# A change to a kernel

A Trainium2 kernel in raw Bass. Each change is traced through the code before it is run; then its result is given, and at the end why.

## The inputs

The reference program's inputs, by name, type and shape:

~~~text
L0_attn_x: float32 [8, 256, 128]
L0_attn_Wq: float32 [512, 128]
L0_attn_Wk: float32 [512, 128]
L0_attn_Wv: float32 [1024, 128]
L0_attn_Wg: float32 [1024, 128]
L0_attn_Wo: float32 [128, 1024]
L0_attn_gn_weight: float32 [1024]
L0_attn_gn_bias: float32 [1024]
L0_ffn_ln1_g: float32 [128]
L0_ffn_ln1_b: float32 [128]
L0_ffn_w_qkv: float32 [128, 384]
L0_ffn_b_qkv: float32 [384]
L0_ffn_w_o: float32 [128, 128]
L0_ffn_b_o: float32 [128]
L0_ffn_ln2_g: float32 [128]
L0_ffn_ln2_b: float32 [128]
L0_ffn_gate_w: float32 [128, 8]
L0_ffn_gate_b: float32 [8]
L0_ffn_W1: float32 [8, 128, 512]
L0_ffn_b1: float32 [8, 512]
L0_ffn_W2: float32 [8, 512, 128]
L0_ffn_b2: float32 [8, 128]
~~~

## The kernel

This version passes the check below. Parts that the changes do not touch are left out, as marked.

~~~python
from contextlib import ExitStack
import numpy as np
import concourse.bass as bass
from concourse import mybir
F32 = mybir.dt.float32
F32R = mybir.dt.float32r
U32 = mybir.dt.uint32
ALU = mybir.AluOpType
ACT = mybir.ActivationFunctionType
AX = mybir.AxisListType
P = 128
SEQ = 256
D = 128
CT = 4
CH = CT * P
CB = CH // SEQ
EPS = 1e-5
HA, DK = 16, 8
VW = 16
GA = 4
# ... lines 21 to 27 stand in the diff
PAGE0 = tuple(sum(PAGES[:i]) for i in range(len(PAGES) + 1))
TILES = PAGE0[-1]
XPAGES = (E - 1) * TT + TILES
WB1, WW2, WB2, WROW = FT * P, FT * P + FT, 2 * FT * P + FT, 2 * FT * P + FT + D
# ... lines 32 to 34 left out
        self.sem, self.per = sem, per
# ... lines 36 to 56 left out
    route = np.concatenate([np.arange(E), page_of, thr.reshape(-1), below.reshape(-1), np.arange(max(PAGES))]).astype(np.float32)
    copies = NT * P * np.arange(2)
    tok = np.arange(P)[:, None, None, None] + P * np.arange(NT) + 2 * copies[:, None, None] + copies[:, None]
# ... lines 60 to 89 left out
def build(nc, a, out):
    x_d = a["L0_attn_x"]
    NTOK = x_d.shape[0] * x_d.shape[1]
    NT = NTOK // P
    NCH = NTOK // CH
    ctx = ExitStack()
    scope = [ctx]
    with ctx:
        def sb(name, shape, dt=F32):
            return scope[0].enter_context(nc.sbuf_tensor(name, shape, dt))
# ... lines 100 to 109 left out
        ident = sb("ident", [P, P])
# ... lines 111 to 113 left out
        route = sb("route", [P, 2 * E + E * TT + E * E + max(PAGES)])
        tok = sb("tok", [P, 2, 2, NT], U32)
        sums = sb("sums", [P, 2, P])
        rw = sb("rw", [P, 8, P])
        rwh = sb("rwh", [P, 16, P], F32R)
# ... lines 119 to 125 stand in the diff
        st = sb("st", [P, CT, 6])
        mv = sb("mv", [P, 2, CT, 2])
        r1 = sb("r1", [P, 2, CT])
        r12 = sb("r12", [P, 2, CT])
        z = sb("z", [P, CT, D])
        rows = sb("rows", [P, 2, 2, CT, DW])
        picked = ExitStack()
# ... lines 133 to 140 stand in the diff
        xt = sb("xt", [P, 8, DW])
        osb = sb("osb", [P, 8, D])
        gw = sb("gw", [P, 2, NT])
        oh8 = sb("oh8", [P, 2, CT, E])
        taken = sb("taken", [P, CT, E])
        cum = sb("cum", [P, NT + 1, E])
# ... lines 147 to 149 left out
        lim = sb("lim", [1, E])
        over = sb("over", [1, E, TT + 1])
        last_page = sb("last_page", [1, E])
        fresh = sb("fresh", [1, E])
        before = sb("before", [1, E, E])
        first = sb("first", [1, E])
        used = sb("used", [1, E])
        nxt = sb("nxt", [1, E])
# ... lines 158 to 164 stand in the diff
        pidx = sb("pidx", [1, TILES], U32)
        moe_only = ExitStack()
        scope[0] = moe_only
        wpack = sb("wpack", [P, E, WROW])
        moe_only.close()
        scope[0] = ctx
# ... lines 171 to 177 left out
        ffn_only = ExitStack()
        scope[0] = ffn_only
        xn = sb("xn", [P, 2, CT, D])
# ... lines 181 to 191 stand in the diff
        x1 = sb("x1", [P, CT, D])
# ... lines 193 to 206 stand in the diff
        on = sb("on", [P, 2, SEQ])
        sg1 = sb("sg1", [P, HR, SEQ])
        zh = sb("zh", [P, SEQ], F32R)
        zl = sb("zl", [P, SEQ], F32R)
        th = sb("th", [P, 2, 2 * SEQ])
# ... lines 212 to 214 left out
        ps = ctx.enter_context(nc.psum_tensor("ps", [P, 8, 512], F32))
        xs_d = nc.dram_tensor("xs", [XPAGES * P, DW], U32, kind="Internal").ap()
        os_d = nc.dram_tensor("os", [4 * NTOK + XPAGES * P, D], F32, kind="Internal").ap()
        ld = {k: ctx.enter_context(nc.semaphore("ld_" + k)) for k in ("x0", "x", "w", "late", "moe", "rwin", "r", "blank")}
        zeroed = sg("zeroed", 0)
        rw_high = sg("rw_high", 0)
        rw_low = sg("rw_low", 0)
        bob = sg("bob", 0)
# ... lines 223 to 230 stand in the diff
            xTp=TILES, xT=TILES, ws=TILES, zps=TILES, hid=FT * TILES, outp=TILES, osb=TILES).items()}
        scattered = [sg("scattered%d" % i, 16 * 2 * CT) for i in range(2)]
        xl = [sg("xl%d" % i, 0) for i in range(8)]
        xo = [sg("xo%d" % i, 0) for i in range(8)]
        gathered = [sg("gat%d" % i, 16) for i in range(8)]
        r = {k: sg("r_" + k, v) for k, v in dict(
            stat=8, rstd=1, z=4, chain_z=1).items()}
# ... lines 238 to 242 left out
        passed = ctx.enter_context(nc.semaphore("passed"))
# ... lines 244 to 247 left out
        c_thr = route[0:1, 2 * E:2 * E + E * TT].rearrange("p (e i) -> p e i", i=TT)
        c_below = route[0:1, 2 * E + E * TT:2 * E + E * TT + E * E].rearrange("p (e k) -> p e k", k=E)
# ... lines 250 to 259 left out
        def opens(n):
            return n % NCH == 0
        def closes(n):
            return n % NCH == NCH - 1
# ... lines 264 to 278 left out
        def x_part(c, t):
            return x_flat[:, (c * CT + t) * D:(c * CT + t + 1) * D]
        def score_banks(u):
# ... lines 282 to 288 stand in the diff
            return {(2, 6): n - 2, (3, 0): n - 2, (3, 7): n - 1}.get((n % NCH, s))
        RANKED_AT = 64
        def rank_bank(n):
            return ps[:, 5, RANKED_AT:RANKED_AT + (CT + 1) * E]
        AT = {piece: t for t, piece in enumerate(("out_t", "merged", "attended", "rows2", "head2", "logits", "route", "ranks", "table"))}
# ... lines 294 to 325 left out
        def wait_earlier(e, sig, n, k):
            if sig(n, k) > 0:
                e.wait_ge(sig.sem, sig(n, k))
# ... lines 329 to 413 left out
        class PoolFfn:
# ... lines 415 to 424 left out
                e.wait_ge(f["stat"].sem, f["stat"](n, 8))
# ... lines 426 to 444 left out
                e.tensor_tensor(r12[:, b, :], r1[:, b, :], ln_t[:, 4, :], ALU.mult).then_inc(f["rstd"].sem, 1)
            @staticmethod
            def rstd(e, n):
                e.wait_ge(f["stat2"].sem, f["stat2"](n, 8))
# ... lines 449 to 452 left out
                e.tensor_tensor(r2[:], ln_t[:, 5, :], mhalf[:], ALU.pow).then_inc(f["rstd2"].sem, 1)
            @staticmethod
            def head(e, n):
                if n == 0:
                    e.wait_ge(ld["w"], 16 * NLD_W)
                else:
                    e.wait_ge(m["osb"].sem, TILES)
                PoolFfn.selections(e, n // NCH)
                PoolFfn.pre(e, n + 1)
            @staticmethod
            def steps(e, n):
# ... lines 464 to 470 stand in the diff
                if not opens(n):
# ... lines 472 to 479 stand in the diff
                if n == 0:
                    e.wait_ge(ld["blank"], 16)
                e.wait_ge(m["sidx"].sem, m["sidx"](n, 1))
                for i in range(CT):
                    for k in range(2):
                        e.indirect_dma_start(xs_d, bass.IndirectOffsetOnAxis(ap=sidx[:, n % 2, k, i:i + 1], axis=0),
                                             rows[:, n % 2, k, i, :].bitcast(U32), None).then_inc(scattered[n % 2].sem, 16)
            @staticmethod
# ... lines 488 to 494 stand in the diff
                PoolFfn.rstd(e, rnd * NCH + NCH - 1)
# ... lines 496 to 501 stand in the diff
        class PoolRet:
            @staticmethod
            def norm(e, c):
                e.wait_ge(r["stat"].sem, r["stat"](c, 8))
                e.sem_inc(passed)
# ... lines 507 to 509 left out
                e.tensor_tensor(r1[:, 0, :], ln_t[:, 0, :], mhalf[:], ALU.pow).then_inc(r["rstd"].sem, 1)
            @staticmethod
            def piece(e, s, c, bb, p):
                if p in SIN:
                    b, i = divmod(SIN.index(p), 2)
                    part = qkr[b][:, bb, 2 * i:2 * i + 2, :]
# ... lines 516 to 553 left out
        def norm_stats(e, n, src, s_, m_, sig):
            for t in range(CT):
                e.bn_stats(s_[:, t, :], src(t)).then_inc(sig.sem, 1)
            for t in range(CT):
                e.wait_ge(sig.sem, sig(n, t + 1))
                e.sem_inc(passed)
                e.bn_aggr(m_[:, t, :], s_[:, t, :]).then_inc(sig.sem, 1)
# ... lines 561 to 566 stand in the diff
                e.wait_ge(f["stat"].sem, f["stat"](n, 8))
                e.wait_ge(f["rstd"].sem, f["rstd"](n, 1))
                for t in range(CT):
                    e.tensor_scalar(z[:, t, :], x_part(n % NCH, t), mv[:, n % 2, t, 0:1], r12[:, n % 2, t:t + 1], ALU.subtract, ALU.mult).then_inc(f["z"].sem, 1)
            @staticmethod
            def pre(e, n):
# ... lines 573 to 582 stand in the diff
                                       ALU.add, ALU.subtract).then_inc(f["low"].sem, 1)
            @staticmethod
# ... lines 585 to 591 stand in the diff
                                rec[:, s % 2, :, :].unsqueeze(3).broadcast_to([P, 2, 4, DK]), ALU.mult).then_inc(f["o_tm"].sem, 1)
            @staticmethod
            def biggest(e, n, s, pr):
                e.wait_ge(f["s_ps"].sem, f["s_ps"](n, 2 * s + pr + 1))
                e.tensor_reduce(msp[:, s % 2, :, 64 * pr + AUG:64 * pr + AUG + 33:32].rearrange("p q j -> p j q"),
                                ps[:, score_banks(2 * s + pr), :].rearrange("p j (q k) -> p j q k", q=2), AX.X, ALU.max, negate=True).then_inc(f["smax"].sem, 1)
            @staticmethod
            def attended(e, n):
                x1c = x1[:].rearrange("p t d -> p (t d)")
                bank = 4 if closes(n) else 5
                e.wait_ge(f["x1p"].sem, f["x1p"](n, 1))
                e.wait_ge(f["xnb"].sem, f["xnb"](n, 1))
                e.tensor_tensor(x1c, ps[:, bank, :], xn[:, n % 2, :, :].rearrange("p t d -> p (t d)"), ALU.add).then_inc(f["x1"].sem, 1)
            @staticmethod
            def stats2(e, n):
                e.wait_ge(f["x1"].sem, f["x1"](n, 1))
                norm_stats(e, n, lambda t: x1[:, t, :], st2, mv2, f["stat2"])
            @staticmethod
            def rows2(e, n):
                e.wait_ge(f["stat2"].sem, f["stat2"](n, 8))
                e.wait_ge(f["rstd2"].sem, f["rstd2"](n, 1))
                if n >= 2:
                    scatter_done(e, n - 2)
                for t in range(CT):
                    e.tensor_scalar(rows[:, n % 2, :, t, 0:D], x1[:, t, :].unsqueeze(1).broadcast_to([P, 2, D]), mv2[:, t, 0:1], r2[:, t:t + 1],
                                    ALU.subtract, ALU.mult).then_inc(f["z2"].sem, 1)
# ... lines 618 to 624 stand in the diff
                e.scalar_tensor_tensor(xc, x1[:].rearrange("p t d -> p (t d)"), 0.5, xc, ALU.mult, ALU.add).then_inc(f["half"].sem, 1)
            @staticmethod
            def head(e, n):
# ... lines 628 to 647 left out
            def steps(e, n):
                old = None if opens(n) else n - 1
                new = None if closes(n) else n + 1
                at = chain(n)
                for s in range(8):
                    bb, g = divmod(s, GA)
                    ahead, behind, known = following(n, s), preceding(n, s), ranked(n, s)
                    e.wait_ge(f["mTp"].sem, f["mTp"](n, s + 1))
# ... lines 656 to 661 stand in the diff
                        DveFfn.low_part(e, new, 0)
                    if s == K and new is not None:
                        DveFfn.low_part(e, new, 1)
                    if known is not None:
                        e.wait_ge(m["rankp"].sem, m["rankp"](known, 1))
                    if s == at["logits"] and old is not None:
# ... lines 668 to 683 stand in the diff
                        DveFfn.rows(e, n + 2)
                    if s == at["attended"] and old is not None:
                        DveFfn.stats2(e, old)
                    if s == at["rows2"] and old is not None:
                        DveFfn.rows2(e, old)
                    if s == at["halved"] and old is not None:
                        DveFfn.halved(e, old)
                    if s == at["logits"] and old is not None:
# ... lines 692 to 701 stand in the diff
                    DveFfn.weigh(e, n, 7)
                if t == AT["attended"]:
                    DveFfn.attended(e, n)
# ... lines 705 to 712 stand in the diff
                if t == AT["route"]:
                    DveFfn.route(e, n)
                if t == AT["ranks"]:
# ... lines 716 to 723 stand in the diff
                e.wait_ge(rw_high.sem, s + 1)
                e.tensor_tensor(rwl[:, 2 * s:2 * s + 2, :], rw_in[:, 2 * s:2 * s + 2, :], rwh[:, 2 * s:2 * s + 2, :].bitcast(F32), ALU.subtract).then_inc(rw_low.sem, 1)
            @staticmethod
            def logits(e, n):
                if n == 0:
                    e.wait_ge(ld["late"], 16 * NLD_LATE)
                e.wait_ge(f["lgp"].sem, f["lgp"](n, 1))
                e.tensor_tensor(lg[:], ps[:, 4 if closes(n) else 5, 0:CT * E].rearrange("p (t x) -> p t x", x=E), gb_bc[:].unsqueeze(1).broadcast_to([P, CT, E]), ALU.add).then_inc(f["lg"].sem, 1)
            @staticmethod
            def choose(e, n):
                e.wait_ge(f["lg"].sem, f["lg"](n, 1))
                e.sem_inc(passed)
                for t in range(CT):
                    e.max(top[:, t, :], lg[:, t, :]).then_inc(f["top"].sem, 1)
                e.wait_ge(f["top"].sem, f["top"](n, 4))
                e.tensor_tensor(dv[:], top[:, :, 1], top[:, :, 0], ALU.subtract).then_inc(f["dv"].sem, 1)
                for t in range(CT):
                    e.max_index(tix[:, t, :], top[:, t, :], lg[:, t, :]).then_inc(f["tix"].sem, 1)
                e.wait_ge(f["tix"].sem, f["tix"](n, 4))
                e.tensor_copy(tif[:], tix[:, :, 0:2]).then_inc(f["dv"].sem, 1)
            @staticmethod
            def route(e, n):
                c = n % NCH
                mine = slice(CT * c, CT * c + CT)
# ... lines 748 to 752 left out
                e.wait_ge(f["dv"].sem, f["dv"](n, 2))
                for i in range(2):
                    e.tensor_tensor(oh8[:, i, :, :], c_iota.unsqueeze(1).broadcast_to([P, CT, E]), tif[:, :, i:i + 1].broadcast_to([P, CT, E]),
                                    ALU.is_equal).then_inc(f["one"].sem, 1)
                e.wait_ge(f["one"].sem, f["one"](n, 2))
                e.tensor_tensor(taken[:], oh8[:, 0, :, :], oh8[:, 1, :, :], ALU.add).then_inc(f["taken"].sem, 1)
                e.wait_ge(f["taken"].sem, f["taken"](n, 1))
                for t in range(CT):
# ... lines 761 to 772 stand in the diff
                e.wait_ge(m["rankp"].sem, m["rankp"](n, 1))
                src = rank_bank(n)
                e.tensor_tensor(pick[:], oh8[:], src[:, 0:CT * E].rearrange("p (t x) -> p t x", x=E).unsqueeze(1).broadcast_to([P, 2, CT, E]),
                                ALU.mult).then_inc(m["pick"].sem, 1)
                e.tensor_copy(lim[:], src[0:1, CT * E:]).then_inc(m["lim"].sem, 1)
            @staticmethod
            def slots(e, n):
                e.wait_ge(m["pick"].sem, m["pick"](n, 1))
                e.tensor_reduce(slotf[:], pick[:], AX.X, ALU.add).then_inc(m["slotf"].sem, 1)
# ... lines 782 to 807 stand in the diff
                e.tensor_tensor(shift[:, 1:], nxt[:], first[:], ALU.subtract).then_inc(sig.sem, 1)
                known(6)
                e.tensor_reduce(eidf[:, 0:NP], past[:, 0:NP, :], AX.X, ALU.add).then_inc(sig.sem, 1)
                known(7)
                e.tensor_tensor(step[:], shift[:, 1:], shift[:, 0:E], ALU.subtract).then_inc(sig.sem, 1)
                known(8)
                e.tensor_scalar(eidx[:, mine], eidf[:, 0:NP], 1.0, -1.0, ALU.mult, ALU.add).then_inc(m["eid"].sem, 1)
                known(9)
                e.tensor_tensor(moved[:, 0:NP, :], past[:, 0:NP, :], step[:].unsqueeze(1).broadcast_to([1, NP, E]), ALU.mult).then_inc(sig.sem, 1)
                known(10)
                e.tensor_reduce(pagef[:, 0:NP], moved[:, 0:NP, :], AX.X, ALU.add).then_inc(sig.sem, 1)
                known(11)
                e.tensor_tensor(pidx[:, mine], pagef[:, 0:NP], jn, ALU.add).then_inc(m["page"].sem, 1)
                if final:
                    e.tensor_copy(nxt[:], c_page[0:1, :]).then_inc(sig.sem, 5)
                else:
                    e.tensor_scalar(used[:], first[:], -1.0, float(NP), ALU.mult, ALU.add).then_inc(sig.sem, 1)
                    known(12)
                    e.tensor_scalar(used[:], used[:], 0.0, None, ALU.max).then_inc(sig.sem, 1)
                    known(13)
                    e.tensor_tensor(used[:], used[:], fresh[:], ALU.min).then_inc(sig.sem, 1)
                    known(14)
                    e.tensor_tensor(nxt[:], nxt[:], used[:], ALU.add).then_inc(sig.sem, 2)
# ... lines 831 to 842 left out
            def evac(e, rnd, t):
# ... lines 844 to 846 left out
                e.wait_ge(m["outp"].sem, k + 1)
                e.tensor_tensor(osb[:, k % 8, :], ps[:, 2 + t % 2, 0:D], ws[:, k % 3, WB2:], ALU.add).then_inc(m["osb"].sem, 1)
            @staticmethod
# ... lines 850 to 855 stand in the diff
                e.scalar_tensor_tensor(xp, got[:, 1, :], gw[:, 1, i:i + 1], xp, ALU.mult, ALU.add).then_inc(f["x_done"].sem, 1)
            @staticmethod
            def experts(e, rnd):
# ... lines 859 to 882 left out
                e.wait_ge(r["stat"].sem, r["stat"](c, 8))
                e.wait_ge(r["rstd"].sem, r["rstd"](c, 1))
# ... lines 885 to 960 left out
        class ActFfn:
# ... lines 962 to 978 left out
            def value_rows(e, n, first=False):
                e.wait_ge(f["vps"].sem, f["vps"](n, 1))
                e.activation(vaug[:, n % 2, 0:CT * HA * VW].rearrange("p (x w) -> p x w", w=VW)[:, :, 0:DK],
# ... lines 982 to 988 stand in the diff
            def merged(e, n):
                e.wait_ge(f["oTp"].sem, f["oTp"](n, 1))
                e.activation(oT[:], ps[:, 5, :], ACT.Identity).then_inc(f["oT"].sem, 1)
            @staticmethod
            def head2_t(e, n):
                e.wait_ge(f["h2Tp"].sem, f["h2Tp"](n, 1))
# ... lines 995 to 1000 stand in the diff
            def head(e, n):
                if n == 0:
                    e.wait_ge(ld["w"], 16 * NLD_W)
                    e.wait_ge(zeroed.sem, 4)
# ... lines 1005 to 1010 left out
                for i, (k, g) in enumerate(FIRST_SPREAD):
                    if not k:
                        ActFfn.strip(e, n, i, k, g, first_spread_bank(i))
            @staticmethod
            def steps(e, n):
                old = None if opens(n) else n - 1
# ... lines 1017 to 1024 stand in the diff
                    grown(2 * s)
                    if new is not None:
                        if s == HT:
                            ActFfn.head_t(e, new)
# ... lines 1029 to 1058 left out
        class ActMoe:
# ... lines 1060 to 1067 left out
            def hidden(e, rnd, t):
# ... lines 1069 to 1072 left out
                for i in range(FT):
                    e.activation(hid[:, t % 2, i, :], ps[:, t % 2, i * P:(i + 1) * P], ACT.Relu,
                                 bias=ws[:, k % 3, WB1 + i:WB1 + i + 1]).then_inc(m["hid"].sem, 1)
# ... lines 1076 to 1086 stand in the diff
            @staticmethod
            def piece(e, s, c, bb, p):
                bank = ps[:, 6 + p % 2, :]
# ... lines 1090 to 1137 left out
        class PeFfn:
# ... lines 1139 to 1149 left out
            def value_rows(e, n, first=False):
                for t in range(CT):
                    last = e.matmul(ps[:, extra_bank(n, V, first), t * D:(t + 1) * D], hT[:, t * P:(t + 1) * P], wv[:], start=True, stop=True)
                last.then_inc(f["vps"].sem, 1)
            @staticmethod
            def spread(e, n, k, g, bank):
                for part, src in enumerate((hi, low)):
                    last = e.matmul(ps[:, bank, :], sel[:, k, part, g, :], src[:, k, :], start=(part == 0), stop=(part == 1))
                last.then_inc(f["spread"].sem, 1)
# ... lines 1159 to 1165 stand in the diff
            @staticmethod
            def scores(e, n, s):
                bb, g = divmod(s, GA)
                lo = bb * SEQ
                if opens(n) and s == 0:
                    e.wait_ge(f["vaug"].sem, f["vaug"](n, 1))
# ... lines 1172 to 1174 left out
                for q in range(2):
                    for u in range(2):
                        for jj in range(2):
                            j = 32 * (2 * u + jj)
                            last = e.matmul(ps[:, 6 * u + jj, q * SEQ:(q + 1) * SEQ], qp[j:j + 32, n % 2, g, lo + q * P:lo + (q + 1) * P],
                                            kp[j:j + 32, n % 2, g, lo:lo + SEQ], start=True, stop=True)
                        if q:
                            last.then_inc(f["s_ps"].sem, 1)
            @staticmethod
            def scores_t(e, n, s, pr):
# ... lines 1185 to 1188 left out
                if pr == 0:
                    e.wait_ge(f["qm"].sem, f["qm"](n, s + 1))
                for q in range(2):
                    for jj in range(2):
                        j = 32 * (2 * pr + jj)
                        last = e.matmul(ps[:, 2 + jj, q * SEQ:(q + 1) * SEQ], kp[j:j + 32, n % 2, g, lo + q * P:lo + (q + 1) * P],
# ... lines 1195 to 1223 stand in the diff
                e.wait_ge(f["o_tm"].sem, f["o_tm"](n, 8))
                transposes(e, lambda t: ps[:, 5, t * P:(t + 1) * P], lambda t: o_tm[:, t, :], f["oTp"])
            @staticmethod
            def attended(e, n, bank):
                e.wait_ge(f["oT"].sem, f["oT"](n, 1))
                for t in range(CT):
                    last = e.matmul(ps[:, bank, t * D:(t + 1) * D], oT[:, t * P:(t + 1) * P], wo[:], start=True, stop=True)
                last.then_inc(f["x1p"].sem, 1)
            @staticmethod
            def head2_t(e, n):
                e.wait_ge(f["z2"].sem, f["z2"](n, 5))
                transposes(e, lambda t: ps[:, 5, t * P:(t + 1) * P], lambda t: rows[:, n % 2, 0, t, 0:D], f["h2Tp"])
            @staticmethod
            def logits(e, n, bank):
                if n == 0:
                    e.wait_ge(ld["late"], 16 * NLD_LATE)
                e.wait_ge(f["h2n"].sem, f["h2n"](n, 1))
                for t in range(CT):
                    last = e.matmul(ps[:, bank, t * E:(t + 1) * E], h2n[:, t * P:(t + 1) * P], gate_w[:], start=True, stop=True)
                last.then_inc(f["lgp"].sem, 1)
# ... lines 1244 to 1290 left out
            def extra_done(e, n, s):
                old = None if opens(n) else n - 1
                new = None if closes(n) else n + 1
                at, known = chain(n), ranked(n, s)
                if s == HT and new is not None:
                    e.wait_ge(f["hT"].sem, f["hT"](new, 1))
                if s == Q and new is not None:
                    e.wait_ge(f["low"].sem, f["low"](new, 1))
                if s == K and new is not None:
                    e.wait_ge(f["low"].sem, f["low"](new, 2))
                if s == V and new is not None:
                    e.wait_ge(f["vaug"].sem, f["vaug"](new, 1))
                if s == at["merged"] and old is not None:
                    e.wait_ge(f["oT"].sem, f["oT"](old, 1))
                if s == at["attended"] and old is not None:
                    e.wait_ge(f["x1"].sem, f["x1"](old, 1))
                if s == at["head2"] and old is not None:
                    e.wait_ge(f["h2n"].sem, f["h2n"](old, 1))
                if s == at["logits"] and old is not None:
                    e.wait_ge(f["lg"].sem, f["lg"](old, 1))
                if known is not None:
                    e.wait_ge(m["pick"].sem, m["pick"](known, 1))
                    e.wait_ge(m["lim"].sem, m["lim"](known, 1))
            @staticmethod
            def steps(e, n):
                new = None if closes(n) else n + 1
                for s in range(8):
                    ahead, behind = following(n, s), preceding(n, s)
# ... lines 1319 to 1322 left out
                        e.wait_ge(evacuated.sem, evacuated(new, g + 1))
                    if ahead:
                        PeFfn.scores(e, *ahead)
# ... lines 1326 to 1346 stand in the diff
                if t == AT["attended"]:
                    PeFfn.attended(e, n, 4)
                if t == AT["head2"]:
                    PeFfn.head2_t(e, n)
                if t == AT["logits"]:
# ... lines 1352 to 1354 left out
        class PeMoe:
# ... lines 1356 to 1358 left out
                e.wait_ge(f["cum"].sem, f["cum"](n, 4))
# ... lines 1360 to 1369 left out
            def hidden(e, rnd, t):
# ... lines 1371 to 1373 left out
                for i in range(FT):
                    last = e.matmul(ps[:, t % 2, i * P:(i + 1) * P], ws[:, k % 3, i * P:(i + 1) * P], hTe[:, t % 2, :], start=True, stop=True)
                last.then_inc(m["zps"].sem, 1)
            @staticmethod
            def out(e, rnd, t):
                k = rnd * TILES + t
                e.wait_ge(m["hid"].sem, FT * (k + 1))
                if t >= 2:
                    e.wait_ge(m["osb"].sem, k - 1)
                for i in range(FT):
                    last = e.matmul(ps[:, 2 + t % 2, 0:D], hid[:, t % 2, i, :], ws[:, k % 3, WW2 + i * D:WW2 + (i + 1) * D], start=(i == 0), stop=(i == FT - 1))
                last.then_inc(m["outp"].sem, 1)
# ... lines 1386 to 1398 stand in the diff
        class PeRet:
            @staticmethod
            def released(e, s, p):
# ... lines 1402 to 1408 left out
            def piece(e, s, c, bb, p):
                if p in OUT:
# ... lines 1411 to 1413 left out
                    for h in range(HR):
                        last = e.matmul(ps[:, 5, t * D:(t + 1) * D], yT[:, bb, h, t * P:(t + 1) * P], rwo[:, h, :], start=(h == 0), stop=(h == HR - 1))
# ... lines 1416 to 1467 left out
                def values(u):
                    h, bb, b = u % HR, u // HR % 2, u % 2
                    e.wait_ge(r["sc"].sem, r["sc"](2 * c, u + 1))
                    if h == 0:
                        e.wait_ge(r["vr"].sem, r["vr"](2 * c, 4 * (u // HR) + 4))
                    if c == 0 and u == 0:
                        e.wait_ge(m["osb"].sem, TILES)
                    wait_earlier(e, r["oh"], 2 * c, 2 * u - 2)
                    v = [vr[:, bb, k, h * P:(h + 1) * P] for k in range(2)]
                    e.matmul(ps[:, 2 + b, 0:P], sc[:, b, 0:P], v[0], start=True, stop=True)
                    e.matmul(ps[:, 2 + b, P:2 * P], sc[:, b, P:2 * P], v[0], start=True, stop=False)
                    e.matmul(ps[:, 2 + b, P:2 * P], sc[:, b, 2 * P:3 * P], v[1], start=False, stop=True).then_inc(r["op"].sem, 1)
# ... lines 1480 to 1510 left out
~~~

## The check

Each version is built for the chip and then run in the instruction-level simulator with its race detector on. The run must end, and the outputs must be finite and agree with the reference within bounds. A version can fail by a data race, a semaphore race, a deadlock, NaN or inf, wrong values, a read of memory that it has not written, or a refusal by the build. The simulator fills memory that was never written with NaN and refuses most reads of bytes that still belong to an earlier tile.

## Change 1, to the kernel above

~~~diff
--- before.py
+++ after.py
@@ -21,7 +21,7 @@
 E, FT = 8, 4
 HR, DR = 8, 64
 AUG = 24
-DW = D + 1
+DW = D + 16
 TT = 16
 PAGES = (9, 8, 22)
 KNOWN = (2, 3, 4)
@@ -119,7 +119,6 @@
         rwl = sb("rwl", [P, 16, P], F32R)
         rwo = sb("rwo", [P, HR, D])
         mhalf = sb("mhalf", [P, CT])
-        bvb = sb("bvb", [P, P])
         vaug = sb("vaug", [P, 2, CT * HA * VW + VW])
         msp = sb("msp", [P, 2, 2, P])
         ln_t = sb("ln_t", [P, 6, CT])
@@ -133,8 +132,6 @@
         sel = picked.enter_context(nc.sbuf_tensor("sel", [P, 2, 2, GA, P], F32R))
         picked.close()
         ws = sb("ws", [P, 3, WROW])
-        hTe = sb("hTe", [P, 2, P])
-        hid = sb("hid", [P, 2, FT, P])
         split = ExitStack()
         rw_in = split.enter_context(nc.sbuf_tensor("rw_in", [P, 16, P], F32))
         split.close()
@@ -158,7 +155,7 @@
         past = sb("past", [1, max(PAGES), E])
         shift = sb("shift", [1, E + 1])
         step = sb("step", [1, E])
-        moved = sb("moved", [1, max(PAGES), E])
+        moved = past
         eidf = sb("eidf", [1, max(PAGES)])
         pagef = sb("pagef", [1, max(PAGES)])
         eidx = sb("eidx", [1, TILES], U32)
@@ -181,11 +178,17 @@
         hT = sb("hT", [P, CH])
         hi = sb("hi", [P, 2, CH], F32R)
         low = sb("low", [P, 2, CH], F32R)
+        scope[0] = tiles_only = ExitStack()
+        hTe = sb("hTe", [P, 2, P])
+        hid = sb("hid", [P, 2, FT, P])
+        tiles_only.close()
+        scope[0] = ffn_only
         qp = sb("qp", [P, 2, GA, CH], F32R)
         kp = sb("kp", [P, 2, GA, CH], F32R)
         qm = sb("qm", [P, 2, SEQ], F32R)
-        pt = sb("pt", [P, 2, 2, 2 * SEQ])
+        pt = sb("pt", [P, 4, 2, 2 * SEQ])
         ou = sb("ou", [P, 2, SEQ])
+        bvb = ou[:, 0, 0:P]
         rec = sb("rec", [P, 2, 2, 4])
         o_tm = sb("o_tm", [P, CT, D])
         oT = sb("oT", [P, CH])
@@ -193,14 +196,14 @@
         st2 = sb("st2", [P, CT, 6])
         mv2 = sb("mv2", [P, CT, 2])
         r2 = sb("r2", [P, CT])
-        h2n = sb("h2n", [P, CH])
+        h2n = oT
         lg = sb("lg", [P, CT, E])
         top = sb("top", [P, CT, 8])
         tix = sb("tix", [P, CT, 8], U32)
         tif = sb("tif", [P, CT, 2])
         dv = sb("dv", [P, CT])
         ev = sb("ev", [P, CT])
-        den = sb("den", [P, CT])
+        den = sb("den", [P, 2, CT])
         ffn_only.close()
         scope[0] = ctx
         oh = sb("oh", [P, 2, 2, P])
@@ -223,8 +226,8 @@
         picks = sg("picks", 7)
         f = {k: sg("f_" + k, v) for k, v in dict(
             stat=8, rstd=1, xn=4, z=4, xnb=1, hTp=1, hT=1, qkp=2, hi=2, low=2, spread=8, strip_q=4, strip_k=4, vps=1, vaug=1,
-            s_ps=16, smax=16, mTp=8, qm=8, st_ps=16, pexp=16, pv=16, ou=8, oqp=8, rec=8, o_tm=8, oTp=1, oT=1,
-            x1p=1, x1=1, stat2=8, rstd2=1, z2=5, h2Tp=1, h2n=1, lgp=1, lg=1, top=4, tix=4, dv=2, ev=1, gw=3, one=2, taken=1, cum=4,
+            s_ps=16, smax=16, mTp=8, qm=8, st_ps=16, pexp=16, pv=8, ou=8, oqp=8, rec=8, o_tm=8, oTp=1, oT=1,
+            x1p=1, x1=1, stat2=8, rstd2=1, z2=5, h2Tp=1, h2n=1, lgp=1, lg=1, top=4, tix=4, dv=2, ev=1, gw=4, one=2, taken=1, cum=4,
             half=1, x1c=4, x_done=4, chain=6, chain2=1).items()}
         m = {k: sg("m_" + k, v) for k, v in dict(
             start=4, rankp=1, pick=1, lim=1, slotf=1, sidx=1, table=16, eid=1, page=1,
@@ -282,7 +285,7 @@
             return slice(0, 2) if u % 2 == 0 else slice(6, 8)
         HT, Q, K, V = 0, 2, 4, 7
         CHAIN = dict(merged=1, attended=3, rows2=4, halved=5, head2=5, logits=6, route=7)
-        CLOSING = dict(merged=1, attended=2, rows2=3, halved=4, head2=4, logits=5, route=6)
+        CLOSING = dict(merged=1, attended=2, rows2=3, halved=7, head2=4, logits=5, route=6)
         def chain(n):
             return CLOSING if closes(n) else CHAIN
         def ranked(n, s):
@@ -464,7 +467,14 @@
                 if n == 0:
                     e.wait_ge(bob.sem, 3)
                 b = n % 2
+                e.wait_ge(f["stat"].sem, f["stat"](n, 8))
+                e.wait_ge(f["rstd"].sem, f["rstd"](n, 1))
+                if n >= 2:
+                    e.wait_ge(f["x1"].sem, f["x1"](n - 2, 1))
+                for t in range(CT):
+                    e.tensor_scalar(xn[:, b, t, :], x_part(n % NCH, t), mv[:, b, t, 0:1], r1[:, b, t:t + 1], ALU.subtract, ALU.mult).then_inc(f["xn"].sem, 1)
                 e.wait_ge(f["xn"].sem, f["xn"](n, 4))
+                e.sem_inc(passed)
                 e.tensor_tensor(xn[:, b, :, :], xn[:, b, :, :], bo_bc[:].unsqueeze(1).broadcast_to([P, CT, D]), ALU.add).then_inc(f["xnb"].sem, 1)
                 if n % NCH < NCH - 2:
                     PoolFfn.pre(e, n + 2)
@@ -472,8 +482,24 @@
                     PoolFfn.rstd(e, n - 1)
                 if n % NCH >= 2:
                     PoolMoe.scatter(e, n - 2)
+                if not opens(n):
+                    PoolFfn.weights(e, n - 1)
                 if closes(n):
                     PoolMoe.scatter(e, n - 1)
+            @staticmethod
+            def weights(e, n):
+                mine = slice(CT * (n % NCH), CT * (n % NCH) + CT)
+                e.wait_ge(f["ev"].sem, f["ev"](n, 1))
+                e.tensor_scalar(den[:, 0, :], ev[:], 2.0, 2.0, ALU.mult, ALU.add).then_inc(f["gw"].sem, 1)
+                e.wait_ge(f["gw"].sem, f["gw"](n, 1))
+                e.sem_inc(passed)
+                e.tensor_tensor(den[:, 1, :], den[:, 0, :], mhalf[:], ALU.pow).then_inc(f["gw"].sem, 1)
+                e.wait_ge(f["gw"].sem, f["gw"](n, 2))
+                e.sem_inc(passed)
+                e.tensor_tensor(gw[:, 0, mine], den[:, 1, :], den[:, 1, :], ALU.mult).then_inc(f["gw"].sem, 1)
+                e.wait_ge(f["gw"].sem, f["gw"](n, 3))
+                e.sem_inc(passed)
+                e.tensor_tensor(gw[:, 1, mine], ev[:], gw[:, 0, mine], ALU.mult).then_inc(f["gw"].sem, 1)
         class PoolMoe:
             @staticmethod
             def scatter(e, n):
@@ -488,7 +514,7 @@
             def out(e, rnd, t):
                 k = rnd * TILES + t
                 e.wait_ge(m["osb"].sem, k + 1)
-                e.indirect_dma_start(os_d, bass.IndirectOffsetOnAxis(ap=xt[:, k % 8, D:DW].bitcast(U32), axis=0),
+                e.indirect_dma_start(os_d, bass.IndirectOffsetOnAxis(ap=xt[:, k % 8, D:D + 1].bitcast(U32), axis=0),
                                      osb[:, k % 8, :], None).then_inc(xo[k % 8].sem, 16)
             @staticmethod
             def experts(e, rnd):
@@ -496,6 +522,7 @@
                 for t in range(TILES):
                     PoolMoe.out(e, rnd, t)
                     if t == AT["table"] - 1:
+                        PoolFfn.weights(e, rnd * NCH + NCH - 1)
                         PoolMoe.scatter(e, rnd * NCH + NCH - 1)
                 if rnd == 0:
                     PoolRet.norm(e, 0)
@@ -561,6 +588,8 @@
         class DveFfn:
             @staticmethod
             def stats(e, n):
+                if n >= 2:
+                    e.wait_ge(f["xn"].sem, f["xn"](n - 2, 4))
                 norm_stats(e, n, lambda t: x_part(n % NCH, t), st, mv[:, n % 2, :, :], f["stat"])
             @staticmethod
             def rows(e, n):
@@ -573,10 +602,6 @@
                 DveFfn.stats(e, n)
                 DveFfn.rows(e, n)
             @staticmethod
-            def residual(e, n):
-                for t in range(CT):
-                    e.tensor_scalar(xn[:, n % 2, t, :], x_part(n % NCH, t), mv[:, n % 2, t, 0:1], r1[:, n % 2, t:t + 1], ALU.subtract, ALU.mult).then_inc(f["xn"].sem, 1)
-            @staticmethod
             def low_part(e, n, k, first=False):
                 e.wait_ge(f["hi"].sem, f["hi"](n, k + 1))
                 e.scalar_tensor_tensor(low[:, k, :], ps[:, extra_bank(n, (Q, K)[k], first), :], vec[:, BQK + k:BQK + k + 1], hi[:, k, :].bitcast(F32),
@@ -585,7 +610,7 @@
             def weigh(e, n, s):
                 bb, g = divmod(s, GA)
                 e.wait_ge(f["oqp"].sem, f["oqp"](n, s + 1))
-                o = ps[:, 5, 0:SEQ].rearrange("p (q j k) -> p q j k", q=2, k=32)
+                o = ps[:, 4, SEQ:2 * SEQ].rearrange("p (q j k) -> p q j k", q=2, k=32)
                 e.reciprocal(rec[:, s % 2, :, :], o[:, :, :, DK]).then_inc(f["rec"].sem, 1)
                 e.wait_ge(f["rec"].sem, f["rec"](n, s + 1))
                 e.tensor_tensor(o_tm[:, 2 * bb:2 * bb + 2, 32 * g:32 * g + 32].rearrange("p q (j k) -> p q j k", k=DK), o[:, :, :, 0:DK],
@@ -618,7 +643,7 @@
                 if n == 0:
                     e.wait_ge(ld["late"], 16 * NLD_LATE)
                 c = n % NCH
-                e.tensor_copy(rows[:, n % 2, :, :, D:DW].bitcast(U32), tok[:, n // NCH, :, CT * c:CT * c + CT].unsqueeze(3)).then_inc(f["z2"].sem, 1)
+                e.tensor_copy(rows[:, n % 2, :, :, D:D + 1].bitcast(U32), tok[:, n // NCH, :, CT * c:CT * c + CT].unsqueeze(3)).then_inc(f["z2"].sem, 1)
             @staticmethod
             def halved(e, n):
                 xc = x_flat[:, n % NCH * CH:(n % NCH + 1) * CH]
@@ -656,6 +681,7 @@
                     e.tensor_tensor(qm[:, s % 2, :], ps[:, 5, 0:SEQ], qp[:, n % 2, g, bb * SEQ:(bb + 1) * SEQ].bitcast(F32), ALU.add).then_inc(f["qm"].sem, 1)
                     if ahead:
                         DveFfn.biggest(e, *ahead, 0)
+                        DveFfn.biggest(e, *ahead, 1)
                     if s == at["attended"] and old is not None:
                         DveFfn.attended(e, old)
                     if s == Q and new is not None:
@@ -668,16 +694,7 @@
                         DveFfn.logits(e, old)
                     if known is not None:
                         DveMoe.picked(e, known)
-                    if ahead:
-                        DveFfn.biggest(e, *ahead, 1)
-                    if behind:
-                        DveFfn.weigh(e, *behind)
-                    if known is not None:
                         DveMoe.slots(e, known)
-                    if closes(n) and s == 1:
-                        DveMoe.table(e, n // NCH, 0)
-                    if s == 0:
-                        DveFfn.residual(e, n)
                     if s == 1 and n % NCH < NCH - 2:
                         DveFfn.stats(e, n + 2)
                     if s == 2 and n % NCH < NCH - 2:
@@ -692,10 +709,16 @@
                         DveFfn.choose(e, old)
                     if s == at["route"] and old is not None:
                         DveFfn.route(e, old)
+                    if closes(n) and s == 1:
+                        DveMoe.table(e, n // NCH, 0, 0)
+                    if closes(n) and s == 4:
+                        DveMoe.table(e, n // NCH, 0, 1)
+                    if n == 0:
+                        DveFfn.split_low(e, s)
                     if closes(n) and s >= 5:
                         DveMoe.stage(e, n // NCH, s - 5)
-                    if n == 0:
-                        DveFfn.split_low(e, s)
+                    if behind:
+                        DveFfn.weigh(e, *behind)
             @staticmethod
             def last_chunk(e, n, t):
                 if t == AT["out_t"]:
@@ -705,8 +728,10 @@
                     DveFfn.stats2(e, n)
                 if t == AT["rows2"]:
                     DveFfn.rows2(e, n)
+                if t == AT["merged"]:
+                    DveMoe.table(e, n // NCH, 1, 0)
                 if t == AT["head2"]:
-                    DveMoe.table(e, n // NCH, 1)
+                    DveMoe.table(e, n // NCH, 1, 1)
                 if t == AT["logits"]:
                     DveFfn.logits(e, n)
                     DveFfn.choose(e, n)
@@ -716,8 +741,10 @@
                     DveMoe.picked(e, n)
                     DveMoe.slots(e, n)
                 if t == AT["table"]:
-                    DveMoe.table(e, n // NCH, 2)
+                    DveMoe.table(e, n // NCH, 2, 0)
                 if t == AT["table"] + 1:
+                    DveMoe.table(e, n // NCH, 2, 1)
+                if t == AT["table"] + 2:
                     DveFfn.halved(e, n)
             @staticmethod
             def split_low(e, s):
@@ -761,12 +788,6 @@
                     if t or c:
                         e.wait_ge(f["cum"].sem, f["cum"](n, t))
                     e.tensor_tensor(cum[:, CT * c + t + 1, :], cum[:, CT * c + t, :], taken[:, t, :], ALU.add).then_inc(f["cum"].sem, 1)
-                e.wait_ge(f["ev"].sem, f["ev"](n, 1))
-                e.tensor_scalar(den[:], ev[:], 2.0, 2.0, ALU.mult, ALU.add).then_inc(f["gw"].sem, 1)
-                e.wait_ge(f["gw"].sem, f["gw"](n, 1))
-                e.reciprocal(gw[:, 0, mine], den[:]).then_inc(f["gw"].sem, 1)
-                e.wait_ge(f["gw"].sem, f["gw"](n, 2))
-                e.tensor_tensor(gw[:, 1, mine], ev[:], gw[:, 0, mine], ALU.mult).then_inc(f["gw"].sem, 1)
         class DveMoe:
             @staticmethod
             def picked(e, n):
@@ -782,26 +803,28 @@
                 e.wait_ge(m["slotf"].sem, m["slotf"](n, 1))
                 e.tensor_copy(sidx[:, n % 2, :, :], slotf[:]).then_inc(m["sidx"].sem, 1)
             @staticmethod
-            def table(e, rnd, i):
+            def table(e, rnd, i, part):
                 G = rnd * len(PAGES) + i
                 NP, mine = PAGES[i], slice(PAGE0[i], PAGE0[i + 1])
                 sig, final = m["table"], i == len(PAGES) - 1
                 jn = c_tile[:, 0:NP]
                 def known(k):
                     e.wait_ge(sig.sem, sig(G, k))
-                if G:
-                    known(0)
-                e.wait_ge(m["lim"].sem, rnd * NCH + KNOWN[i])
-                e.scalar_tensor_tensor(over[:, :, 0:TT], lim[:].unsqueeze(2).broadcast_to([1, E, TT]), 0.0 if final else float(1 - P), c_thr,
-                                       ALU.add, ALU.is_gt).then_inc(sig.sem, 1)
-                known(1)
-                e.tensor_reduce(last_page[:], over[:], AX.X, ALU.add).then_inc(sig.sem, 1)
-                known(2)
-                e.tensor_tensor(fresh[:], last_page[:], nxt[:], ALU.subtract).then_inc(sig.sem, 1)
-                known(3)
-                e.tensor_tensor(before[:], fresh[:].unsqueeze(1).broadcast_to([1, E, E]), c_below, ALU.mult).then_inc(sig.sem, 1)
-                known(4)
-                e.tensor_reduce(first[:], before[:], AX.X, ALU.add).then_inc(sig.sem, 1)
+                if part == 0:
+                    if G:
+                        known(0)
+                    e.wait_ge(m["lim"].sem, rnd * NCH + KNOWN[i])
+                    e.scalar_tensor_tensor(over[:, :, 0:TT], lim[:].unsqueeze(2).broadcast_to([1, E, TT]), 0.0 if final else float(1 - P), c_thr,
+                                           ALU.add, ALU.is_gt).then_inc(sig.sem, 1)
+                    known(1)
+                    e.tensor_reduce(last_page[:], over[:], AX.X, ALU.add).then_inc(sig.sem, 1)
+                    known(2)
+                    e.tensor_tensor(fresh[:], last_page[:], nxt[:], ALU.subtract).then_inc(sig.sem, 1)
+                    known(3)
+                    e.tensor_tensor(before[:], fresh[:].unsqueeze(1).broadcast_to([1, E, E]), c_below, ALU.mult).then_inc(sig.sem, 1)
+                    known(4)
+                    e.tensor_reduce(first[:], before[:], AX.X, ALU.add).then_inc(sig.sem, 1)
+                    return
                 known(5)
                 e.tensor_tensor(past[:, 0:NP, :], jn.unsqueeze(2).broadcast_to([1, NP, E]), first[:].unsqueeze(1).broadcast_to([1, NP, E]),
                                 ALU.is_ge).then_inc(sig.sem, 1)
@@ -850,6 +873,8 @@
             def combine(e, rnd, i):
                 xp = x_sb[:, i, :]
                 got = rows[:, i // CT % 2, :, i % CT, 0:D]
+                if i % CT == 0:
+                    e.wait_ge(f["gw"].sem, f["gw"](rnd * NCH + i // CT, 4))
                 e.wait_ge(gathered[i % 8].sem, gathered[i % 8](rnd * NT // 8 + i // 8 + 1, 0))
                 e.scalar_tensor_tensor(xp, got[:, 0, :], gw[:, 0, i:i + 1], xp, ALU.mult, ALU.add).then_inc(f["x1c"].sem, 1)
                 e.wait_ge(f["x1c"].sem, rnd * NT + i + 1)
@@ -982,7 +1007,7 @@
                              ps[:, extra_bank(n, V, first), :].rearrange("p (x k) -> p x k", k=DK), ACT.Identity).then_inc(f["vaug"].sem, 1)
             @staticmethod
             def evac_out(e, n, s):
-                e.wait_ge(f["pv"].sem, f["pv"](n, 2 * s + 2))
+                e.wait_ge(f["pv"].sem, f["pv"](n, s + 1))
                 wait_earlier(e, f["oqp"], n, s - 1)
                 e.activation(ou[:, s % 2, :], ps[:, 4, 0:SEQ], ACT.Identity).then_inc(f["ou"].sem, 1)
             @staticmethod
@@ -995,6 +1020,8 @@
                 e.activation(h2n[:], ps[:, 5, :], ACT.Identity, scale=vec[:, G2:G2 + 1], bias=vec[:, L2B:L2B + 1]).then_inc(f["h2n"].sem, 1)
             @staticmethod
             def weights(e, n):
+                if n:
+                    e.wait_ge(f["gw"].sem, f["gw"](n - 1, 4))
                 e.wait_ge(f["dv"].sem, f["dv"](n, 1))
                 e.activation(ev[:], dv[:], ACT.Exp).then_inc(f["ev"].sem, 1)
             @staticmethod
@@ -1017,8 +1044,8 @@
                 new = None if closes(n) else n + 1
                 def grown(u):
                     e.wait_ge(f["st_ps"].sem, f["st_ps"](n, u + 1))
-                    wait_earlier(e, f["pv"], n, u - 1)
-                    e.activation(pt[:, u % 2, :, :], ps[:, 2:4, :], ACT.Exp, scale=float(DK) ** -0.5).then_inc(f["pexp"].sem, 1)
+                    wait_earlier(e, f["pv"], n, u // 2 - 1)
+                    e.activation(pt[:, u % 4, :, :], ps[:, 2:4, :], ACT.Exp, scale=float(DK) ** -0.5).then_inc(f["pexp"].sem, 1)
                 at = chain(n)
                 for s in range(8):
                     behind = preceding(n, s)
@@ -1076,11 +1103,12 @@
             @staticmethod
             def experts(e, rnd):
                 n = rnd * NCH + NCH - 1
-                ActFfn.evac_out(e, n, 7)
                 ActMoe.turned(e, rnd, 0)
                 for t in range(TILES):
                     if t + 1 < TILES:
                         ActMoe.turned(e, rnd, t + 1)
+                    if t == 0:
+                        ActFfn.evac_out(e, n, 7)
                     ActMoe.hidden(e, rnd, t)
                     ActFfn.last_chunk(e, n, t)
         class ActRet:
@@ -1159,7 +1187,6 @@
             @staticmethod
             def maxima_t(e, n, s):
                 e.wait_ge(f["smax"].sem, f["smax"](n, 2 * s + 2))
-                wait_earlier(e, f["o_tm"], n, s - 1)
                 for q in range(2):
                     last = e.transpose(ps[:, 5, q * P:(q + 1) * P], msp[:, s % 2, q, :], ident[:])
                 last.then_inc(f["mTp"].sem, 1)
@@ -1195,29 +1222,26 @@
                                         qm[j:j + 32, s % 2, :], start=True, stop=True)
                 last.then_inc(f["st_ps"].sem, 1)
             @staticmethod
-            def values(e, n, s, pr):
+            def values(e, n, s):
                 bb, g = divmod(s, GA)
-                u = 2 * s + pr
-                e.wait_ge(f["pexp"].sem, f["pexp"](n, u + 1))
-                if n == 0 and u == 0:
+                e.wait_ge(f["pexp"].sem, f["pexp"](n, 2 * s + 2))
+                if n == 0 and s == 0:
                     e.wait_ge(bob.sem, 3)
                     e.wait_ge(zeroed.sem, 4)
-                if opens(n) and n and u == 0:
+                if opens(n) and n and s == 0:
                     e.wait_ge(r["on"].sem, r["on"](2 * NCH, 0))
-                if pr == 0:
-                    wait_earlier(e, f["ou"], n, s)
-                for jj in range(2):
-                    j = 2 * pr + jj
-                    for k in range(2):
+                wait_earlier(e, f["o_tm"], n, s)
+                for k in range(2):
+                    for j in range(4):
                         at = ((2 * bb + k) * HA + 4 * g + j) * VW
-                        last = e.matmul(ps[32 * j:32 * j + 32, 4, 0:SEQ], vaug[:, n % 2, at:at + 32], pt[:, u % 2, jj, k * SEQ:(k + 1) * SEQ],
+                        last = e.matmul(ps[32 * j:32 * j + 32, 4, 0:SEQ], vaug[:, n % 2, at:at + 32], pt[:, (2 * s + j // 2) % 4, j % 2, k * SEQ:(k + 1) * SEQ],
                                         start=(k == 0), stop=(k == 1), tile_position=(0, 32 * j))
                 last.then_inc(f["pv"].sem, 1)
             @staticmethod
             def out_t(e, n, s):
                 e.wait_ge(f["ou"].sem, f["ou"](n, s + 1))
                 for q in range(2):
-                    last = e.transpose(ps[:, 5, q * P:(q + 1) * P], ou[:, s % 2, q * P:(q + 1) * P], ident[:])
+                    last = e.transpose(ps[:, 4, SEQ + q * P:SEQ + (q + 1) * P], ou[:, s % 2, q * P:(q + 1) * P], ident[:])
                 last.then_inc(f["oqp"].sem, 1)
             @staticmethod
             def merged(e, n):
@@ -1326,21 +1350,19 @@
                     PeFfn.scores_t(e, n, s, 0)
                     PeFfn.extra(e, n, s)
                     if behind:
-                        PeFfn.values(e, *behind, 1)
+                        PeFfn.values(e, *behind)
                     PeFfn.scores_t(e, n, s, 1)
                     if new is not None and s in SPREAD:
                         e.wait_ge(f["smax"].sem, f["smax"](ahead[0], 2 * ahead[1] + 1))
                         for i, (k, g) in enumerate(SPREAD[s]):
                             e.wait_ge(f["low"].sem, f["low"](new, k + 1))
                             PeFfn.spread(e, new, k, g, i)
-                    PeFfn.extra_done(e, n, s)
                     if behind:
                         PeFfn.out_t(e, *behind)
-                    PeFfn.values(e, n, s, 0)
+                    PeFfn.extra_done(e, n, s)
             @staticmethod
             def last_chunk(e, n, t):
                 if t == AT["out_t"]:
-                    wait_earlier(e, f["o_tm"], n, 7)
                     PeFfn.out_t(e, n, 7)
                 if t == AT["merged"]:
                     PeFfn.merged(e, n)
@@ -1386,13 +1408,14 @@
             @staticmethod
             def experts(e, rnd):
                 n = rnd * NCH + NCH - 1
-                PeFfn.values(e, n, 7, 1)
                 PeMoe.turned(e, rnd, 0)
                 for t in range(TILES + 1):
                     if t + 1 < TILES:
                         PeMoe.turned(e, rnd, t + 1)
                     if t < TILES:
                         PeMoe.hidden(e, rnd, t)
+                    if t == 0:
+                        PeFfn.values(e, n, 7)
                     if t:
                         PeMoe.out(e, rnd, t - 1)
                     PeFfn.last_chunk(e, n, t)
~~~

### Trace

1. Hunks in order.
 - `DW` 129 to 144: widths of `rows`, `xt`, `xs_d`; index column is `D:D+1`.
 - `bvb` becomes `ou[:, 0, 0:P]`.
 - `hTe`/`hid` move over `qp`.
 - `moved = past`, `h2n = oT`.
 - `pt` gets 4 slots, `den` 2.
 - `pv` 16 to 8, `gw` 3 to 4; `halved` at 7 when closing.
 - Pool takes over the `xn` residual and the gate weights (`weights`).
 - DVE `stats` waits on `xn`; `weigh` reads bank 4 columns 256:512 and moves to the step's end; `biggest` 1 and `slots` move up; `table` splits in two.
 - `combine` and ACT `weights` gain `gw` waits.
 - ACT/PE use one `values` per s; `out_t` writes bank 4; values(7) and evac_out(7) move after the first expert work.

2. `pt`. `grown(u)` writes slot u%4 after `pv`(n, u//2-1). At u=4 the slot is 0, last used by u=0 (s=0); the wait is pv(n,1), which is values(0). At u=0 of chunk 1 the wait is count 7, values(0,6), which used u=12,13, slots 0 and 1. At u=15 it is pv 6, values(5), which used u=10,11, slots 2 and 3. Values reads `(2*s + j//2) % 4` after pexp 2s+2. Exact.

3. Bank 4. values(s) writes columns 0:256 after o_tm(n,s), so weigh(s-1) has finished reading. ACT evac waits pv(s+1). `out_t` waits ou(s+1), so ACT has left the bank. DVE weigh waits oqp(s+1), and the next values waits for that weigh. No two engines meet in the bank. Written bits: with k outer and j inner, the four outputs sit in four quadrants, and the Trainium skill's PSUM page says `first_mm` clears bank × quadrant, so j=1 does not clear j=0. `out_t` starts only after all groups end. Attended and logits use bank 4 only for a closing chunk, after o_tm 8.

4. Bank 5. The removed `wait_earlier(e, f["o_tm"], n, s - 1)` in `maxima_t` guarded weigh's read of bank 5, which is gone. The printed bank 5 extras are still awaited by `extra_done` before the next s.

5. Does the later `weigh` make a cycle? PE at s needs o_tm(n,s-1), given at the end of DVE step s-1. That DVE step waits on qm inputs, s_ps of `ahead` (both pairs issued before scores_t), extras, and oqp. PE issues all these in step s-1 before its own `extra_done`. Merged(old) at s=1 needs weigh(old,7), at the end of DVE s=0; its out_t was issued at PE s=0. `o_tm` is rewritten by weigh(n+1,0) only after oqp, which follows the merged transposes on PE; matmuls complete in order by the tensor engine page. No cycle.

6. `biggest` 1 early: scores writes banks 0,1 and 6,7 before scores_t(s,0). Spread into banks 0 and 1 still waits smax `2 * ahead[1] + 1`, the pair 0 maximum of `ahead`. Order on DVE remains 0 then 1. Closed.

7. Pool residual. It waits stat(n,8), rstd(n,1) and x1(n-2,1), covering `mv`, `r1` and the last reader of `xn[:, b]`. Among the FFN pieces, `mv` is rewritten by stats(n+2) after xn(n,4), and `r1` by Pool's own pre(n+2), which waits stat(n+2), hence after xn(n). The in-place add waits xn 4. `x_part(n)` is changed by `halved(n)` only after x1(n), which needs xnb(n). Operands are SBUF and [P,1] pointers of one dtype, so legal on Pool.
 Cycle? stats(2) in step 0 needs xn(0), which needs bob 3 and stat(0); the bob producers are left out. Step 3 has no stats(n+2). For n=4, x1(2) is long done. Whether the round-two `xn` write by Pool trails all retention readers depends on left-out lines; Pool's `head` precedes it, and `pre(n + 1)` waits stat(5,8).

8. Gate weights. Four increments: den0, den1, gw0, gw1, each awaited before its reader; (2+2e)^-0.5 squared is 1/(2+2e), given `mhalf`'s existing use as a pow exponent of -1/2. ACT rewrites the single `ev` after gw(n-1,4). Pool step 1 does weights(0), step 2 weights(1) after scatter(0) whose sidx comes at DVE (2,6), step 3 weights(2), and experts t=7 weights(3). ev(3) comes from `choose` at t=5, with no DVE wait on gw before then. `combine` waits gw(…,4) at every chunk head. Closed.

9. Table. Part 0 makes counts 1..5; part 1 gives past 6, shift 7, eidf 8, step 9, moved 10, pagef 11, then 5 more, or 12, 13, 14 and +2: 16. `moved = past` is written after known(9), when eidf (8) has read `past`; it is elementwise on the same indices. Table 0 at s=1 needs lim 2: picked(1) was at s=0 of chunk 3. Its part 1 at s=4 precedes stage at s=5. Table 1 needs lim 3, from (3,7). Table 2 needs lim 4 at t=7; it completes at t=9, before page 17. `first`, `nxt` and `fresh` are untouched between the parts. `halved` at s=7 still precedes attended(3), which rewrites `x1`.

10. `hTe`/`hid` over `qp`. In ffn_only: xn 4096, hT 2048, hi 4096, low 4096, so they occupy 14336..19456. `qp` is there too, 8192 bytes per slot, so they lie in slot 0 (chunk 2 when closing at 3). DVE's last read of `qp` is for qm(3,8), which PE waited on before scores_t(7); PE scores precede the `turned` transposes that ACT awaits. Retention: oh 2048, on 2048, sg1 8192, zh 1024, zl 1024 end at 14336, so `th` falls on 14336..18432, over `hTe`/`hid`. `th`'s writer is left out; retention matmuls are issued on PE after the experts' out, so a writer awaiting one would trail the last `hid` read.

11. `bvb` in `ou`: ou is first written after pv(0,1), and values(0,0) waits bob 3, which must cover the bvb reads. bob's lines are left out. `h2n = oT`: it is written after h2Tp, which follows z2, x1 and x1p, the last oT read; the next merged follows logits on PE. Closed.

12. values(7) now follows turned 0, turned 1 and hidden(0). ACT's evac_out(7) precedes its hidden(0) and waits pv 8. Of ACT, PE hidden(0) needs only turned(0), so no cycle between the two. out(0) on bank 2 follows values' pexp 16 wait. The bank of `turned` is left out.

13. `DW`: are columns 129..143 of `rows` written? The printed writers cover 0:D and D:D+1 only, while the scatter reads `rows[:, n % 2, k, i, :].bitcast(U32)`, all 144. An initial fill, if any, is left out. If none, fill bytes move as integers through `xs_d` and `xt`. Printed uses take only D:D+1, for the index; `rows` belongs to no earlier tile. No arithmetic touches the padding, but a strict unwritten-read check would catch it. This remains the open risk.

14. Space: outside ffn -512-5120-704+960+480 = -4896; inside +8192-2048+16 = +6160. Net about +1264 bytes per partition if ffn_only is the peak; the total cannot be formed.

15. Weighing: all printed orders close: pt by pv, bank 4 by o_tm, ev by gw. The riskiest access is the scatter's read of the padding columns, closed only by their never being used as floats; the `th` overlap comes next, closed by PE order. The forecast is a pass.

Verdict before the run: it passes the check (chance of passing: 69 in 100).

### Result

The version read memory that it had not written, or went out of bounds.

~~~text
RuntimeError: Attempt to read data for sbuf tensor rows (id: 34) accessed memory that's partially uninitialized
~~~

## Trying a fix

Step 13 found this fault. The message names `rows`: with `DW` at 144 the scatter takes columns 0 to 143, while `0:D` and `D:D + 1` fill only 129. The copy at `D:D + 1` can fill the other 15, and a repair there keeps the width.

~~~diff
--- before.py
+++ after.py
@@ -644,5 +644,5 @@
                     e.wait_ge(ld["late"], 16 * NLD_LATE)
                 c = n % NCH
-                e.tensor_copy(rows[:, n % 2, :, :, D:D + 1].bitcast(U32), tok[:, n // NCH, :, CT * c:CT * c + CT].unsqueeze(3)).then_inc(f["z2"].sem, 1)
+                e.tensor_copy(rows[:, n % 2, :, :, D:DW].bitcast(U32), tok[:, n // NCH, :, CT * c:CT * c + CT].unsqueeze(3).broadcast_to([P, 2, CT, DW - D])).then_inc(f["z2"].sem, 1)
             @staticmethod
             def halved(e, n):
~~~

The copy now writes all 16 columns from 128 to 143 of each row before its scatter, with the same single `z2` increment and no new space. Column 128 still holds the index. Both shapes are 128 by 2 by 4 by 16. The risk is a second fault that the first one hid: the left-out fill of `xs_d`, the place of `th`, or another order in this large change. Chance of passing: 73 in 100.

The patched version passed the check.

The pass confirms that the 15 columns were the missing writes; the patched version was not run on a chip. The patch cures the fault: the bytes are truly written before the scatter, under the same `z2` increment. It keeps the width and adds no wait, but repeats the index in every padding column on each chunk. Filling `D + 1:DW` of both slots once, with an ordering wait before the first scatter from each slot, should also do.

## Why change 1 failed

The rule comes from the check: a DMA's read of source bytes never written is an error, whether or not anyone uses them. The original kernel has the same scatter line, but there `DW` was `D + 1`, and the `tok` copy filled `D:DW`, so the whole row was written.

On a chip the padding would likely do no harm: it travels as raw U32 without a cast, and the printed consumers use only `0:D` and `D:D+1`. Some readers of `xt` are left out and the failing version has no chip run, so this is a judgement from the printed code.

The trace in hindsight. Step 13 reached the place and listed the right columns, then let it go. It said "No arithmetic touches the padding", and step 15 took that as closing the access, although step 13 had itself noted that a strict unwritten-read check would object. The stated check is that strict.

The other escape was "An initial fill, if any, is left out". The original needed no fill, since its two writers covered the row, and the diff, printed whole, adds none for the new columns. A left-out fill of the whole row could not be ruled out, but nothing printed gave reason to count on one.

Steps 2, 9 and 14 recount correctly. Step 10's order for `th` rests on a left-out writer; the patch leaves that overlap as it was, and the patched version passed the check.

To carry over. When a change widens a tile's row while the writers keep to named columns, compare the columns written with every whole-row read, DMA sources included. Under a checker of unwritten bytes, unused padding that a DMA's source covers counts as read.
